# A change to a kernel

A Trainium2 kernel in raw Bass. Each change is traced through the code before it is run; then its result is given, and at the end why.

## The inputs

From the reference program:

~~~python
kernel_name = 'mk_flamingo_gated_d1_seqx_r8_024e00'
~~~

The reference program's inputs, by name, type and shape:

~~~text
x: float32 [32, 56, 128]
ctx_1024: float32 [32, 1500, 128]
g_xattn: float32 [1]
g_ffn: float32 [1]
L0_xattn_Wq: float32 [128, 1024]
L0_xattn_Wk: float32 [128, 1024]
L0_xattn_Wv: float32 [128, 1024]
L0_xattn_Wo: float32 [1024, 128]
L0_ffn_gamma1: float32 [128]
L0_ffn_Wq: float32 [128, 128]
L0_ffn_bq: float32 [128]
L0_ffn_Wdown: float32 [128, 64]
L0_ffn_bdown: float32 [64]
L0_ffn_Wup: float32 [64, 256]
L0_ffn_bup: float32 [256]
L0_ffn_Wo: float32 [128, 128]
L0_ffn_bo: float32 [128]
L0_ffn_gamma2: float32 [128]
L0_ffn_Wg: float32 [128, 8]
L0_ffn_bg: float32 [8]
L0_ffn_We: float32 [8, 128, 128]
~~~

## The kernel

This version passes the check below. Parts that the changes do not touch are left out, as marked.

~~~python
from contextlib import ExitStack
import numpy as np
import concourse.bass as bass
from concourse import mybir
ALU = mybir.AluOpType
ACT = mybir.ActivationFunctionType
AX = mybir.AxisListType
F32 = mybir.dt.float32
BF16 = mybir.dt.bfloat16
S = 56
D = 128
NP = 16
G = 64
TG = G + S
T = 2 * S
GT = 2 * T
DK = 64
C = 8
NT = 14
FH = 16
FD = 8
E = 8
L = 64
HP = 6
NC = 2
WARM_UP = 7
HIDE = -1e30
LN_EPS = 1e-5
RMS_EPS = 1e-6
COL_G1, COL_G2, COL_GATES, COL_WQ, COL_WO, COL_WG, COL_BQ, COL_BO, COL_BG, COLS = 0, 1, 2, 4, 132, 260, 268, 396, 524, 532
def first_step(f):
    return (128 * (f + 1) + T - 1) // T
TILE_AT = {first_step(f): f for f in range(NT)}
LAST_STEP = first_step(NT - 1) + 2
def fills_before(s):
    return 12 + 2 * (s - 2) + 2 * min(s - 2, 12)
def build(nc, xp, x_t, ctx2, ctx_t, wq, wk, wv_t, wo, fw, fup, fdn, fwe, out):
    with ExitStack() as stack:
        def sb(name, shape, dt=F32):
            return stack.enter_context(nc.sbuf_tensor(name, shape, dt))
        def two(name, shape, dt=F32):
            return [sb(f"{name}_{i}", shape, dt) for i in range(2)]
        def sem(name):
            return stack.enter_context(nc.semaphore(name))
        ps_a = stack.enter_context(nc.psum_tensor("ps_a", [128, 2, 512], F32))
        ps_b = stack.enter_context(nc.psum_tensor("ps_b", [128, 2, 512], F32))
        ps_c = stack.enter_context(nc.psum_tensor("ps_c", [128, 2, 512], F32))
        ps_e = stack.enter_context(nc.psum_tensor("ps_e", [128, 2, 512], F32))
# ... lines 49 to 56 left out
        xT = sb("xT", [128, NP * T])
        cT = sb("cT", [128, NP * T])
        ctx_sb = sb("ctx_sb", [128, 2 * NP, D])
        wq_sb = sb("wq_sb", [128, C, 128])
        wqc = sb("wqc", [128, C, 128])
        wk_sb = sb("wk_sb", [128, C, 128])
        wvt_sb = sb("wvt_sb", [128, C, D])
        wo_sb = sb("wo_sb", [128, C, D])
        m_sb = sb("m_sb", [128, C, 2, D])
# ... lines 66 to 74 left out
        gates = sb("gates", [128, 2])
        st1 = sb("st1", [128, NP, 6])
        mv1 = sb("mv1", [128, NP, 2])
        ve1 = sb("ve1", [128, NP])
        rstd1 = sb("rstd1", [128, NP])
        qT = two("qT", [128, C, GT])
        kT = two("kT", [128, C, GT])
        nmax = two("nmax", [128, 2, C], BF16)
        probs = two("probs", [128, C, 2, G])
        psums = two("psums", [128, C, 2])
        prinv = two("prinv", [128, C, 2])
        probsT = two("probsT", [128, C, T])
        zT = two("zT", [128, C, 2, T])
        x1T = sb("x1T", [128, NP * T])
        exb = [sb(f"exb_{i}", [128, E + 2, D]) for i in range(3)]
        st2 = two("st2", [128, 6])
# ... lines 91 to 133 left out
        a_full = (s["a0_full"], s["a1_full"])
        stored = (s["stored0"], s["stored1"])
        a_free = (s["a0_free"], s["a1_free"])
        def score_banks(p):
            return ps_c if p == 1 else ps_b
        block = stack.enter_context(nc.Block())
        @block.sync
        def _(sp):
            sp.dma_start(wk_sb[:, 0:4, :], wk[:, 0:512].rearrange("d (c f) -> d c f", c=4)).then_inc(s["wk0_in"], 16)
            sp.dma_start(cT[:, 0:GT], ctx_t[:, 0:GT]).then_inc(s["cT0_in"], 16)
            sp.dma_start(wq_sb[:, 0:4, :], wq[:, 0:512].rearrange("d (c f) -> d c f", c=4)).then_inc(s["wq0_in"], 16)
            sp.dma_start(xp_sb[:, 0:2, :], xp[:, 0:2, :]).then_inc(s["xp0_in"], 16)
            sp.dma_start(wvt_sb[:, :, :], wv_t.rearrange("(c p) d -> p c d", c=C)).then_inc(s["wvt_in"], 16)
            sp.dma_start(wo_sb[:, :, :], wo.rearrange("(c p) f -> p c f", c=C)).then_inc(s["wo_in"], 16)
            sp.dma_start(ctx_sb[:, 0:4, :], ctx2[:, 0:4, :]).then_inc(s["ctx0_in"], 16)
            sp.dma_start(xT[:, GT:], x_t[:, GT:]).then_inc(s["xT_in"], 16)
            sp.dma_start(cT[:, GT:], ctx_t[:, GT:]).then_inc(s["cT_in"], 16)
            sp.dma_start(fw_sb[:, :], fw).then_inc(s["fw_in"], 16)
            sp.dma_start(fup_sb[0:L + 1, :], fup).then_inc(s["fup_in"], 16)
            sp.dma_start(fdn_sb[0:L, :], fdn).then_inc(s["fdn_in"], 16)
            sp.dma_start(xp_sb[:, 2:NP, :], xp[:, 2:NP, :]).then_inc(s["xp_in"], 16)
            sp.dma_start(fwe_sb[:, :, :], fwe.rearrange("e d f -> d e f")).then_inc(s["fwe_in"], 16)
            sp.dma_start(ctx_sb[:, 4:8, :], ctx2[:, 4:8, :]).then_inc(s["ctx1_in"], 16)
            sp.dma_start(ctx_sb[:, 8:16, :], ctx2[:, 8:16, :]).then_inc(s["ctx2_in"], 16)
            sp.dma_start(ctx_sb[:, 16:32, :], ctx2[:, 16:32, :]).then_inc(s["ctx3_in"], 16)
            for f in range(NT):
                sp.wait_ge(s["out_ready"], f + 1)
                sp.dma_start(out[f * 128:(f + 1) * 128, :], out_sb[f % 2][:, :]).then_inc(stored[f % 2], 16)
            for b in range(2):
                sp.wait_ge(stored[b], 8 * NT)
        @block.gpsimd
        def _(pool):
# ... lines 166 to 181 left out
            def row_scales(lo, hi, n):
                pool.wait_ge(s["moments1"], hi)
                nc.gpsimd.tensor_scalar(ve1[:, lo:hi], mv1[:, lo:hi, 1], LN_EPS, float(DK), ALU.add, ALU.mult).then_inc(s["var1"], 1)
                pool.wait_ge(s["var1"], n)
                nc.gpsimd.tensor_tensor(rstd1[:, lo:hi], ve1[:, lo:hi], minus_half[:, lo:hi], ALU.pow).then_inc(s["rstd1_ready"], 1)
            def norm(p):
                pool.wait_ge(s["prinv_ready"], p + 1)
                pr = probs[p % 2]
                nc.gpsimd.tensor_tensor(pr[0:TG, NC:C, :, 0:S], pr[0:TG, NC:C, :, 0:S],
                                        prinv[p % 2][0:TG, NC:C, :].unsqueeze(3).to_broadcast([TG, C - NC, 2, S]),
                                        ALU.mult).then_inc(s["norm_pool"], 1)
# ... lines 193 to 232 left out
            def first_scale(f):
                pool.wait_ge(s["moments2"], f + 1)
                nc.gpsimd.tensor_scalar(ve2[f % 2][:, 0:1], mv2[f % 2][:, 1:2], LN_EPS, 1.0, ALU.add, ALU.mult)
                nc.gpsimd.tensor_scalar(ve2[f % 2][:, 1:2], mv2[f % 2][:, 1:2], 1 + RMS_EPS, LN_EPS * RMS_EPS,
                                        ALU.mult, ALU.add).then_inc(s["var2"], 1)
                pool.wait_ge(s["var2"], f + 1)
                nc.gpsimd.tensor_tensor(rstd2[f % 2][:, :], ve2[f % 2][:, :], minus_half[:, 0:2], ALU.pow).then_inc(s["rstd2_ready"], 1)
# ... lines 240 to 261 left out
        def _(act):
            act.dma_start(wk_sb[:, 4:8, :], wk[:, 512:1024].rearrange("d (c f) -> d c f", c=4)).then_inc(s["wk1_in"], 16)
            act.dma_start(xT[:, 0:GT], x_t[:, 0:GT]).then_inc(s["xT0_in"], 16)
            act.dma_start(wq_sb[:, 4:8, :], wq[:, 512:1024].rearrange("d (c f) -> d c f", c=4)).then_inc(s["wq1_in"], 16)
            act.wait_ge(s["consts"], 1)
            nc.scalar.activation(junk[:, 0:1], minus_half[:, 0:1], ACT.Exp)
            def project(dst, k, n):
                b = 1 - k % 2
                act.wait_ge(a_full[b], n)
                nc.scalar.copy(dst[:, 2 * k:2 * k + 2, :],
                               ps_a[:, b, 0:2 * GT].rearrange("p (c t) -> p c t", c=2)).then_inc(a_free[b], 1)
            def project_last(dst, k, n, ready):
                b = 1 - k % 2
                act.wait_ge(a_full[b], n)
                nc.scalar.copy(dst[:, 2 * k:2 * k + 2, :],
                               ps_a[:, b, 0:2 * GT].rearrange("p (c t) -> p c t", c=2)).then_inc(a_free[b], 1)
                act.wait_ge(a_free[b], n)
                act.sem_inc(s[ready], 1)
            def mixed(p, bt, n):
                z = zT[p % 2]
                for r in range(2):
                    act.wait_ge(a_full[r], n)
                    nc.scalar.copy(z[:, :, r, bt * S:(bt + 1) * S],
                                   ps_a[:, r, 0:C * S].rearrange("p (c q) -> p c q", c=C)).then_inc(a_free[r], 1)
            def exps(p):
                act.wait_ge(s["shifted"], p + 1)
                act.wait_ge(s["rstd1_ready"], 1 if p < 2 else 2)
                nc.scalar.activation(probs[p % 2][0:TG, :, :, 0:S].rearrange("p c r k -> p r c k"),
                                     score_banks(p)[0:TG, :, 0:C * S].rearrange("p r (c k) -> p r c k", c=C), ACT.Exp,
                                     scale=rstd1[0:TG, p:p + 1]).then_inc(s["probs_exp"], 1)
            def turned_probs(p):
                for half, done in enumerate(("p_lo", "p_hi")):
                    act.wait_ge(s[done], p + 1)
                    nc.scalar.copy(
                        probsT[p % 2][:, half * 4:(half + 1) * 4, :].rearrange("p c (b q) -> p c b q", b=2),
                        score_banks(p)[:, half, :].rearrange("p (c b q) -> p c b q", c=4, b=2)[:, :, :, 0:S]).then_inc(s["pT_ready"], 1)
            def x1_copy(f):
                act.wait_ge(s["f1_made"], f + 1)
                if f >= 3:
                    act.wait_ge(s["out_ready"], f - 2)
                nc.scalar.copy(exb[f % 3][:, E + 1, :], ps_e[:, f % 2, 0:D]).then_inc(s["x1_copied"], 1)
            def kv_copy(f):
                act.wait_ge(s["qkv_ready"], f + 1)
                nc.scalar.copy(ps_e[:, f % 2, 2 * D:4 * D], fqkv[f % 2][:, D:3 * D]).then_inc(s["kv_copied"], 1)
            def head_exps(f):
                act.wait_ge(s["lshift_ready"], f + 1)
                nc.scalar.activation(e_sb[f % 2][:, :, :].rearrange("p h g -> p (h g)"), ps_e[:, f % 2, 0:2 * D], ACT.Exp,
                                     scale=float(FD) ** -0.5).then_inc(s["e_ready"], 1)
            def o_copy(f):
                act.wait_ge(s["o_turned"], f + 1)
                nc.scalar.copy(oT[f % 2][:, :], ps_c[:, 0, 0:128]).then_inc(s["oT_ready"], 1)
            def squares(f):
                act.wait_ge(s["x2_ready"], f + 1)
                nc.scalar.activation(junk[:, :], x2[f % 2][:, :], ACT.Square, accum_out=ssq[f % 2][:, :]).then_inc(s["ssq_ready"], 1)
                nc.scalar.activation(exb[f % 3][:, E, :], x2[f % 2][:, :], ACT.Copy, scale=gates[:, 1:2])
            def x2_copy(f):
                act.wait_ge(s["x2_turned"], f + 1)
                nc.scalar.copy(x2T[f % 2][:, :], ps_c[:, 0, 128:256]).then_inc(s["x2T_ready"], 1)
            def gate_exps(f):
                act.wait_ge(s["gmax_ready"], f + 1)
                nc.scalar.activation(gexp[f % 2][:, :], glog[f % 2][:, :], ACT.Exp, bias=gmax[f % 2][:, :],
                                     accum_out=gsum[f % 2][:, :]).then_inc(s["gexp_ready"], 1)
            def experts(f):
                act.wait_ge(s["gate_ready"], f + 1)
                for e in range(E):
                    if e % 4 == 0:
                        act.wait_ge(s["experts_made"], 2 * f + 1 + e // 4)
                    last = nc.scalar.activation(exb[f % 3][:, e, :], ps_c[:, e // 4, (e % 4) * D:(e % 4 + 1) * D],
                                                ACT.Copy, scale=gate[f % 2][:, e:e + 1])
                last.then_inc(s["experts_ready"], 1)
            def project_all(dst, n):
                for k in range(4):
                    b = 1 - k % 2
                    act.wait_ge(a_full[b], n + k // 2)
                    nc.scalar.copy(dst[:, 2 * k:2 * k + 2, :],
                                   ps_a[:, b, 0:2 * GT].rearrange("p (c t) -> p c t", c=2)).then_inc(a_free[b], 1)
            project_all(kT[0], 1)
            act.wait_ge(s["wq_centred"], 1)
            nc.scalar.copy(wqc[:, 0:4, :], ps_e[:, 0, :].rearrange("p (c f) -> p c f", c=4)).then_inc(s["wqc_copied_act"], 1)
            project_all(qT[0], 3)
            exps(0)
            exps(1)
            act.wait_ge(s["fw_in"], 16)
            nc.scalar.activation(gates[:, :], fw_sb[:, COL_GATES:COL_GATES + 2], ACT.Tanh).then_inc(s["gates_ready"], 1)
            project_all(qT[1], 5)
            turned_probs(0)
            mixed(0, 0, 7)
            turned_probs(1)
            mixed(0, 1, 8)
            for k in range(2):
                act.wait_ge(a_full[1 - k], 9)
                nc.scalar.copy(kT[1][:, 2 * k:2 * k + 2, :],
                               ps_a[:, 1 - k, 0:2 * GT].rearrange("p (c t) -> p c t", c=2)).then_inc(a_free[1 - k], 1)
            mixed(1, 0, 10)
            for k in range(2, 4):
                act.wait_ge(a_full[3 - k], 11)
                nc.scalar.copy(kT[1][:, 2 * k:2 * k + 2, :],
                               ps_a[:, 3 - k, 0:2 * GT].rearrange("p (c t) -> p c t", c=2)).then_inc(a_free[3 - k], 1)
            mixed(1, 1, 12)
            for t in range(2, LAST_STEP + 1):
                fa, fb, fc = (TILE_AT.get(t - k) for k in range(3))
                n = fills_before(t)
                more = t // 2 + 1 < NP // 2
                dst = (qT, kT)[t % 2][(t // 2 + 1) % 2]
                if fc is not None:
                    o_copy(fc)
                if t < NP:
                    exps(t)
                if fc is not None:
                    squares(fc)
                    x2_copy(fc)
                if more:
                    project(dst, 0, n + 1)
                    project(dst, 1, n + 1)
                if fb is not None:
                    head_exps(fb)
                if fa is not None:
                    x1_copy(fa)
                if more:
                    project(dst, 2, n + 2)
                    project(dst, 3, n + 2)
                    n += 2
                if fc is not None:
                    gate_exps(fc)
                if t < NP:
                    turned_probs(t)
                    mixed(t, 0, n + 1)
                if fc is not None:
                    experts(fc)
                if fa is not None:
                    kv_copy(fa)
                if t < NP:
                    mixed(t, 1, n + 2)
        @block.vector
        def _(dve):
            for i in range(2):
                nc.vector.memset(probs[i][:, :, :, S:G], 0.0).then_inc(s["pads_zeroed"], 1)
            def rows(lo, hi):
                for p in range(lo, hi):
                    ins = nc.vector.bn_stats(st1[:, p, :], xp_sb[:, p, :])
                return ins
            def score_max(p):
                dve.wait_ge(s["scores_made"], p + 1)
                nc.vector.tensor_reduce(nmax[p % 2][0:TG, :, :], score_banks(p)[0:TG, :, 0:C * S].rearrange("p r (c k) -> p r c k", c=C),
                                        AX.X, ALU.max, negate=True).then_inc(s["nmax_ready"], 1)
            def prob_sums(p):
                dve.wait_ge(s["probs_exp"], p + 1)
                nc.vector.tensor_reduce(psums[p % 2][0:TG, :, :], probs[p % 2][0:TG, :, :, 0:S], AX.X, ALU.add).then_inc(s["psum_ready"], 1)
            def norm(p):
                dve.wait_ge(s["psum_ready"], p + 1)
                nc.vector.reciprocal(prinv[p % 2][0:TG, :, :], psums[p % 2][0:TG, :, :]).then_inc(s["prinv_ready"], 1)
                dve.wait_ge(s["prinv_ready"], p + 1)
                pr = probs[p % 2]
                nc.vector.tensor_tensor(pr[0:TG, 0:NC, :, 0:S], pr[0:TG, 0:NC, :, 0:S],
                                        prinv[p % 2][0:TG, 0:NC, :].unsqueeze(3).to_broadcast([TG, NC, 2, S]),
                                        ALU.mult).then_inc(s["norm_dve"], 1)
            def new_x1(p):
                dve.wait_ge(s["y_made"], p + 1)
                nc.vector.scalar_tensor_tensor(out=x1T[:, p * T:(p + 1) * T], in0=ps_a[:, 0, 0:T], scalar=gates[:, 0:1],
                                               in1=xT[:, p * T:(p + 1) * T], op0=ALU.mult, op1=ALU.add).then_inc(s["x1T_ready"], 1)
            def tile_stats(f):
                dve.wait_ge(s["x1_copied"], f + 1)
                nc.vector.bn_stats(st2[f % 2][:, :], exb[f % 3][:, E + 1, :]).then_inc(s["stats2"], 1)
                dve.wait_ge(s["stats2"], f + 1)
                nc.vector.bn_aggr(mv2[f % 2][:, :], st2[f % 2][:, :]).then_inc(s["moments2"], 1)
            def scaled_qkv(f):
                dve.wait_ge(s["rstd2_ready"], f + 1)
                nc.vector.scalar_tensor_tensor(out=fqkv[f % 2][:, :], in0=ps_e[:, f % 2, D:4 * D], scalar=rstd2[f % 2][:, 1:2],
                                               in1=bias[:, :], op0=ALU.mult, op1=ALU.add).then_inc(s["qkv_ready"], 1)
            def products(f):
                dve.wait_ge(s["kv_copied"], f + 1)
                nc.vector.tensor_tensor(
                    prod1[:, HP:FH, :, :],
                    ps_e[:, f % 2, 2 * D:3 * D].rearrange("p (g d) -> p g d", g=FH).unsqueeze(1).to_broadcast([128, FH - HP, FH, FD]),
                    fqkv[f % 2][:, HP * FD:D].rearrange("p (h d) -> p h d", h=FH - HP).unsqueeze(2).to_broadcast([128, FH - HP, FH, FD]),
                    ALU.mult).then_inc(s["prod1_ready"], 1)
            def logits(f):
                dve.wait_ge(s["prod1_ready"], f + 1)
                dve.wait_ge(s["prod1_pool"], f + 1)
                nc.vector.tensor_reduce(ps_e[:, f % 2, 0:2 * D].rearrange("p (h g) -> p h g", h=FH), prod1[:, :, :, :],
                                        AX.X, ALU.add).then_inc(s["logit_ready"], 1)
            def shifted_logits(f):
                lg = ps_e[:, f % 2, 0:2 * D].rearrange("p (h g) -> p h g", h=FH)
                dve.wait_ge(s["logit_ready"], f + 1)
                nc.vector.tensor_reduce(lmax[f % 2][:, :], lg, AX.X, ALU.max).then_inc(s["lmax_ready"], 1)
                dve.wait_ge(s["lmax_ready"], f + 1)
                nc.vector.tensor_tensor(lg, lg, lmax[f % 2][:, :].unsqueeze(2).to_broadcast([128, FH, FH]),
                                        ALU.subtract).then_inc(s["lshift_ready"], 1)
# ... lines 450 to 467 left out
            def new_x2(f):
                dve.wait_ge(s["o_made"], f + 1)
                dve.wait_ge(s["ub_ready"], f + 1)
                nc.vector.tensor_tensor(x2[f % 2][:, :], ps_c[:, 1, 0:D], ub_sb[f % 2][:, :], ALU.add).then_inc(s["x2_ready"], 1)
            def gate_logits(f):
                dve.wait_ge(s["glog_made"], f + 1)
                dve.wait_ge(s["r2_ready"], f + 1)
                nc.vector.scalar_tensor_tensor(out=glog[f % 2][:, :], in0=ps_c[:, 1, 256:256 + E], scalar=r2[f % 2][:, :],
                                               in1=fw_sb[:, COL_BG:COL_BG + E], op0=ALU.mult, op1=ALU.add).then_inc(s["glog_ready"], 1)
                dve.wait_ge(s["glog_ready"], f + 1)
                nc.vector.tensor_reduce(gmax[f % 2][:, :], glog[f % 2][:, :], AX.X, ALU.max, negate=True).then_inc(s["gmax_ready"], 1)
            def gate_sum(f):
                dve.wait_ge(s["gexp_ready"], f + 1)
                nc.vector.reciprocal(ginv[f % 2][:, :], gsum[f % 2][:, :]).then_inc(s["ginv_ready"], 1)
# ... lines 482 to 491 left out
            for r in range(2):
                dve.wait_ge(s["m_made"], 1 + r)
                nc.vector.tensor_copy(m_sb[:, 0:4, r, :], ps_e[:, r, :].rearrange("p (c f) -> p c f", c=4)).then_inc(s["m_copied"], 1)
            prob_sums(0)
            norm(0)
            prob_sums(1)
            norm(1)
            for r in range(2):
                dve.wait_ge(s["m_made"], 3 + r)
                nc.vector.tensor_copy(m_sb[:, 4:8, r, :], ps_e[:, r, :].rearrange("p (c f) -> p c f", c=4)).then_inc(s["m_copied"], 1)
            dve.wait_ge(s["fup_in"], 16)
            nc.vector.tensor_copy(bdb[0:L + 1, :], fup_sb[0:L + 1, 2 * D:2 * D + 1].to_broadcast([L + 1, 128])).then_inc(s["bdb_ready"], 1)
# ... lines 504 to 508 left out
            dve.wait_ge(s["up_made"], 1)
            nc.vector.tensor_scalar(w1[:, D:3 * D], ps_e[:, 0, 0:2 * D], fw_sb[:, COL_G1:COL_G1 + 1], None, ALU.mult).then_inc(s["w1_ready"], 1)
            dve.wait_ge(s["up_made"], 2)
            nc.vector.tensor_copy(bias[:, D:3 * D], ps_e[:, 1, 0:2 * D]).then_inc(s["bias_copied"], 1)
# ... lines 513 to 517 left out
            for p in range(2, NP):
                ins = nc.vector.bn_aggr(mv1[:, p, :], st1[:, p, :])
            ins.then_inc(s["moments1"], 13)
            dve.wait_ge(s["fwe_in"], 16)
            nc.vector.tensor_scalar(fwe_sb[:, :, :], fwe_sb[:, :, :], fw_sb[:, COL_G2:COL_G2 + 1], None, ALU.mult).then_inc(s["experts_scaled"], 1)
            dve.wait_ge(s["gates_ready"], 1)
            new_x1(0)
            for t in range(2, LAST_STEP + 1):
                fa, fb, fc = (TILE_AT.get(t - k) for k in range(3))
                if fb is not None:
# ... lines 528 to 533 left out
                    new_x2(fc)
                if fb is not None:
                    shifted_logits(fb)
                if t <= NP:
                    new_x1(t - 1)
                if t < NP:
                    prob_sums(t)
                    norm(t)
# ... lines 542 to 555 left out
        def _(pe):
            pe.wait_ge(s["consts"], 2)
            for _n in range(WARM_UP):
                nc.tensor.matmul(ps_b[:, 0, 0:128], ident[:, :], ident[:, :], start=True, stop=True)
            def mm(o, lhsT, rhs, start=True, stop=True):
                return nc.tensor.matmul(o, lhsT, rhs, start=start, stop=stop, skip_group_check=True)
            def project(w, src, g, k, n):
                b = 1 - k % 2
                if n > 1:
                    pe.wait_ge(a_free[b], n - 1)
                for j in range(2):
                    ins = mm(ps_a[:, b, j * GT:(j + 1) * GT], w[:, 2 * k + j, :], src[:, g * GT:(g + 1) * GT])
                ins.then_inc(a_full[b], 1)
            def scores(p):
                banks, q, k, t0 = score_banks(p), qT[p // 2 % 2], kT[p // 2 % 2], p % 2 * T
                if p >= 2:
                    pe.wait_ge(s["pT_ready"], 2 * p)
                for r in range(2):
                    mm(banks[0:TG, r, 0:C * S], ident_b[0:TG, 0:TG], hide_b[0:TG, :, :].rearrange("p c k -> p (c k)"), stop=False)
                for ch in range(C):
                    for bt, r in ((0, 0), (1, 1), (1, 0), (0, 1)):
                        t = slice(t0 + bt * S, t0 + (bt + 1) * S)
                        ins = mm(banks[bt * G:bt * G + S, r, ch * S:(ch + 1) * S], q[r * G:(r + 1) * G, ch, t],
                                 k[r * G:(r + 1) * G, ch, t], start=False, stop=False)
                ins.then_inc(s["scores_made"], 1)
            def shift(p):
                pe.wait_ge(s["nmax_ready"], p + 1)
                for r in range(2):
                    ins = mm(score_banks(p)[0:TG, r, 0:C * S], ident_b[0:TG, 0:TG],
                             nmax[p % 2][0:TG, r, :].unsqueeze(2).to_broadcast([TG, C, S]), start=False)
                ins.then_inc(s["shifted"], 1)
            def turn_probs(p):
                pe.wait_ge(s["norm_dve"], p + 1)
                pe.wait_ge(s["norm_pool"], p + 1)
                for ch in range(C):
                    ins = nc.tensor.transpose(score_banks(p)[:, ch // 4, ch % 4 * 128:ch % 4 * 128 + TG],
                                              probs[p % 2][0:TG, ch, :, :].rearrange("p r k -> p (r k)"), ident[0:TG, 0:TG])
                    if ch % 4 == 3:
                        ins.then_inc(s["p_hi" if ch // 4 else "p_lo"], 1)
            def mix(p, bt, n):
                if bt == 0:
                    pe.wait_ge(s["pT_ready"], 2 * p + 2)
                    if p >= 14:
                        pe.wait_ge(s["x1T_ready"], p)
                for r in range(2):
                    pe.wait_ge(a_free[r], n - 1)
                    mm(ps_a[:, r, 0:C * S], ctx_sb[r * G:r * G + S, 2 * p + bt, :],
                       probsT[p % 2][r * G:r * G + S, :, bt * S:(bt + 1) * S]).then_inc(a_full[r], 1)
            def new_y(p, half, n):
                if half == 0:
                    pe.wait_ge(a_free[1], n)
                    pe.wait_ge(a_free[0], n)
                for h in range(8 * half, 8 * half + 8):
                    ins = mm(ps_a[:, 0, 0:T], m_sb[:, h // 2, h % 2, :], zT[p % 2][:, h // 2, h % 2, :], start=(h == 0), stop=(h == 15))
                if half:
                    ins.then_inc(s["y_made"], 1)
            def first(f):
                if f >= 2:
                    pe.wait_ge(s["prod2_ready"], f - 1)
                mm(ps_e[:, f % 2, :], x1T[:, f * 128:(f + 1) * 128], wx[:, :]).then_inc(s["f1_made"], 1)
            def turn_o(f):
                pe.wait_ge(s["onorm_ready"], f + 1)
                if f > 0:
                    pe.wait_ge(s["experts_ready"], f)
                nc.tensor.transpose(ps_c[:, 0, 0:128], onorm[f % 2][:, :], ident[:, :]).then_inc(s["o_turned"], 1)
            def new_o(f):
                pe.wait_ge(s["oT_ready"], f + 1)
                mm(ps_c[:, 1, 0:D], oT[f % 2][:, :], fw_sb[:, COL_WO:COL_WO + D]).then_inc(s["o_made"], 1)
            def turn_x2(f):
                pe.wait_ge(s["x2_ready"], f + 1)
                nc.tensor.transpose(ps_c[:, 0, 128:256], x2[f % 2][:, :], ident[:, :]).then_inc(s["x2_turned"], 1)
            def gate_logits(f):
                pe.wait_ge(s["x2T_ready"], f + 1)
                mm(ps_c[:, 1, 256:256 + E], x2T[f % 2][:, :], fwg_sb[:, :]).then_inc(s["glog_made"], 1)
            def expert_half(f, n):
                if n == 0:
                    pe.wait_ge(s["glog_ready"], f + 1)
                mm(ps_c[:, n, :], x2T[f % 2][:, :], fwe_sb[:, n * 4:(n + 1) * 4, :].rearrange("p e f -> p (e f)")).then_inc(s["experts_made"], 1)
            def combine(half):
                for c in range(4 * half, 4 * half + 4):
                    for r in range(2):
                        ins = mm(ps_e[:, r, c % 4 * D:(c % 4 + 1) * D], wvt_sb[r * G:(r + 1) * G, c, :], wo_sb[r * G:(r + 1) * G, c, :])
                        if c % 4 == 3:
                            ins.then_inc(s["m_made"], 1)
            pe.wait_ge(s["cT0_in"], 16)
            for k in range(4):
                if k % 2 == 0:
                    pe.wait_ge(s["wk1_in" if k else "wk0_in"], 16)
                project(wk_sb, cT, 0, k, 1 + k // 2)
            pe.wait_ge(s["consts"], 4)
            for n in range(2):
                pe.wait_ge(s["wq1_in" if n else "wq0_in"], 16)
                mm(ps_e[:, n, :], cmat[:, :], wq_sb[:, 4 * n:4 * n + 4, :].rearrange("p c f -> p (c f)")).then_inc(s["wq_centred"], 1)
            pe.wait_ge(s["xT0_in"], 16)
            for k in range(4):
                if k % 2 == 0:
                    pe.wait_ge(s["wqc_copied_dve" if k else "wqc_copied_act"], 1)
                project(wqc, xT, 0, k, 3 + k // 2)
            pe.wait_ge(s["mask_ready"], 1)
            for b in range(2):
                pe.wait_ge(a_free[b], 4)
            scores(0)
            scores(1)
# ... lines 659 to 662 left out
            shift(1)
            pe.wait_ge(s["xT_in"], 16)
            for k in range(4):
                project(wqc, xT, 1, k, 5 + k // 2)
            pe.wait_ge(s["pads_zeroed"], 2)
            turn_probs(0)
            pe.wait_ge(s["m_copied"], 2)
            combine(1)
            pe.wait_ge(s["ctx0_in"], 16)
            mix(0, 0, 7)
            turn_probs(1)
            pe.wait_ge(s["m_copied"], 4)
            pe.wait_ge(s["fdn_in"], 16)
            mm(ps_e[:, 0, 0:2 * D], fdn_sb[0:L, :], fup_sb[0:L, 0:2 * D]).then_inc(s["up_made"], 1)
            pe.wait_ge(s["bdb_ready"], 1)
            mm(ps_e[:, 1, 0:2 * D], bdb[0:L + 1, :], fup_sb[0:L + 1, 0:2 * D]).then_inc(s["up_made"], 1)
            mix(0, 1, 8)
            pe.wait_ge(s["cT_in"], 16)
            project(wk_sb, cT, 1, 0, 9)
            project(wk_sb, cT, 1, 1, 9)
            mix(1, 0, 10)
            pe.wait_ge(s["w1_ready"], 1)
            mm(ps_e[:, 0, 0:3 * D], cmat[:, :], w1[:, :]).then_inc(s["wx_made"], 1)
            project(wk_sb, cT, 1, 2, 11)
            project(wk_sb, cT, 1, 3, 11)
            mix(1, 1, 12)
            new_y(0, 0, 12)
            new_y(0, 1, 12)
            for t in range(2, LAST_STEP + 1):
                fa, fc = TILE_AT.get(t), TILE_AT.get(t - 2)
                n = fills_before(t)
                more = t // 2 + 1 < NP // 2
                w, src = ((wqc, xT), (wk_sb, cT))[t % 2]
                if t < NP:
                    if t in (2, 4, 8):
                        pe.wait_ge(s[{2: "ctx1_in", 4: "ctx2_in", 8: "ctx3_in"}[t]], 16)
                    scores(t)
                if fc is not None:
                    turn_o(fc)
                if t <= NP:
                    if t == 2:
                        pe.wait_ge(s["x1T_ready"], 1)
                    new_y(t - 1, 0, n)
                if t < NP:
                    shift(t)
                if fc is not None:
                    new_o(fc)
                if t <= NP:
                    new_y(t - 1, 1, n)
                if fc is not None:
                    turn_x2(fc)
                if more:
                    project(w, src, t // 2 + 1, 0, n + 1)
                    pe.wait_ge(s["x1T_ready"], t)
                    project(w, src, t // 2 + 1, 1, n + 1)
                if fc is not None:
                    gate_logits(fc)
                if fa is not None:
                    if fa == 0:
                        pe.wait_ge(s["wx_ready"], 1)
                        pe.wait_ge(s["bias_copied"], 1)
                    pe.wait_ge(s["x1T_ready"], t)
                    first(fa)
                if more:
                    project(w, src, t // 2 + 1, 2, n + 2)
                    project(w, src, t // 2 + 1, 3, n + 2)
                    n += 2
                if t < NP:
                    turn_probs(t)
                if fc is not None:
                    if fc == 0:
                        pe.wait_ge(s["experts_scaled"], 1)
                    expert_half(fc, 0)
                if t < NP:
                    mix(t, 0, n + 1)
                if fc is not None:
                    expert_half(fc, 1)
                if t < NP:
                    mix(t, 1, n + 2)
def kernel(**inputs):
    import concourse.bacc as bacc
    from concourse.bass_utils import run_bass_kernel_spmd
    def rows(a, n):
        return np.ascontiguousarray(np.broadcast_to(np.asarray(a).reshape(1, -1), (n, np.asarray(a).size)))
    i = {k: np.asarray(v) for k, v in inputs.items()}
    x = i["x"]
    ctx = i["ctx_1024"][:, :S, :]
    xp = np.zeros((2, G, NP, D), np.float32)
    xp[:, :S] = x.reshape(NP, 2, S, D).transpose(1, 2, 0, 3)
    ctx2 = np.zeros((2, G, 2 * NP, D), np.float32)
    ctx2[:, :S] = ctx.transpose(1, 0, 2)
    col = lambda a: a.reshape(-1, 1)
    fw = np.concatenate([
        col(i["L0_ffn_gamma1"]), col(i["L0_ffn_gamma2"]), rows(i["g_xattn"], D), rows(i["g_ffn"], D),
        i["L0_ffn_Wq"], i["L0_ffn_Wo"], i["L0_ffn_Wg"], rows(i["L0_ffn_bq"], D), rows(i["L0_ffn_bo"], D),
        rows(i["L0_ffn_bg"], D)], axis=1)
    up = np.concatenate([i["L0_ffn_Wup"], rows(i["L0_ffn_bup"], 1)], axis=0).reshape(L + 1, FH, 2, FD)
    down_b = np.concatenate([col(i["L0_ffn_bdown"]), np.ones((1, 1), np.float32)], axis=0)
    fup = np.concatenate([up[:, :, 0, :].reshape(L + 1, D), up[:, :, 1, :].transpose(0, 2, 1).reshape(L + 1, D), down_b], axis=1)
    laid = {
        "xp": xp.reshape(128, NP, D), "x_t": x.reshape(-1, D).T, "ctx2": ctx2.reshape(128, 2 * NP, D),
        "ctx_t": ctx.reshape(-1, D).T, "wq": i["L0_xattn_Wq"], "wk": i["L0_xattn_Wk"], "wv_t": i["L0_xattn_Wv"].T,
        "wo": i["L0_xattn_Wo"], "fw": fw, "fup": fup, "fdn": i["L0_ffn_Wdown"].T, "fwe": i["L0_ffn_We"],
    }
    nc = bacc.Bacc("TRN2", target_bir_lowering=False, num_devices=1)
    arrays, args = {}, []
    for name, a in laid.items():
        a = np.ascontiguousarray(a)
        arrays[f"in_{name}"] = a
        args.append(nc.dram_tensor(f"in_{name}", a.shape, mybir.dt.from_np(a.dtype), kind="ExternalInput").ap())
    out = nc.dram_tensor("out", (NP * T, D), F32, kind="ExternalOutput").ap()
    build(nc, *args, out)
    r = run_bass_kernel_spmd(nc, [arrays], core_ids=[0])
    return r.results[0]["out"].reshape(x.shape)
~~~

## The check

Each version is built for the chip and then run in the instruction-level simulator with its race detector on. The run must end, and the outputs must be finite and agree with the reference within bounds. A version can fail by a data race, a semaphore race, a deadlock, NaN or inf, wrong values, a read of memory that it has not written, or a refusal by the build. The simulator fills memory that was never written with NaN and refuses most reads of bytes that still belong to an earlier tile. The race detector takes semaphore waits and drains, with what follows from them, as order. Queue order serves between TensorE's matmuls and transposes, except in the row-tile case below; on another engine it does not order a compute instruction's write after an earlier compute instruction's read, whatever the distance. It also counts as data races, when nothing orders them, two engines on one PSUM bank and 32-partition quadrant, reads included; two matmuls from different row tiles of one tiling mode into one bank and quadrant; and two Pool instructions in which different Q7 cores both read or both write the same 16 partitions, the cores being counted from each operand's start partition. A wait on an engine's compute instruction covers its earlier compute instructions. Most reads of SBUF or PSUM bytes last written under another tensor's name are refused, padding included.

## Change 1, to the kernel above

~~~diff
--- before.py
+++ after.py
@@ -28,12 +28,55 @@
 LN_EPS = 1e-5
 RMS_EPS = 1e-6
 COL_G1, COL_G2, COL_GATES, COL_WQ, COL_WO, COL_WG, COL_BQ, COL_BO, COL_BG, COLS = 0, 1, 2, 4, 132, 260, 268, 396, 524, 532
-def first_step(f):
-    return (128 * (f + 1) + T - 1) // T
-TILE_AT = {first_step(f): f for f in range(NT)}
-LAST_STEP = first_step(NT - 1) + 2
-def fills_before(s):
-    return 12 + 2 * (s - 2) + 2 * min(s - 2, 12)
+Y_RUNS = [(0, 2), (2, 2), (4, 2), (6, 2), (8, 2)] + [(p, 1) for p in range(10, NP)]
+RUN_AT = {p + n: k for k, (p, n) in enumerate(Y_RUNS)}
+RUN_OF = {q: k for k, (p, n) in enumerate(Y_RUNS) for q in range(p, p + n)}
+def tiles_at():
+    at, step = {}, 0
+    for f in range(NT):
+        p, n = Y_RUNS[RUN_OF[(128 * (f + 1) - 1) // T]]
+        step = max(step + 1, p + n)
+        at[step] = f
+    return at
+TILE_AT = tiles_at()
+LAST_STEP = max(TILE_AT) + 2
+LAST_RUN = {f: RUN_OF[(128 * (f + 1) - 1) // T] for f in range(NT)}
+PROJECT_AT = {t: [(k, t // 2 + 1, n) for k in "qk" for n in range(4)] for t in range(3, NP - 2, 2)}
+def bank_uses():
+    uses, count, runs = {}, [0, 0], [0]
+    def fill(name, b):
+        count[b] += 1
+        uses[name] = (b, count[b], runs[0] if b == 0 else 0)
+    def projections(kind, g, which=range(4)):
+        for k in which:
+            fill((kind, g, k), 1 - k % 2)
+    def mixes(p, bt):
+        for r in range(2):
+            fill(("z", p, bt, r), r)
+    projections("k", 0)
+    projections("q", 0)
+    projections("q", 1)
+    mixes(0, 0)
+    mixes(0, 1)
+    projections("k", 1, (0, 1))
+    mixes(1, 0)
+    projections("k", 1, (2, 3))
+    mixes(1, 1)
+    for t in range(2, LAST_STEP + 1):
+        if t in RUN_AT:
+            uses["y", RUN_AT[t]] = tuple(count)
+            runs[0] += 1
+        for kind, g, k in PROJECT_AT.get(t, ()):
+            projections(kind, g, (k,))
+        if t < NP:
+            mixes(t, 0)
+            mixes(t, 1)
+    return uses
+USES = bank_uses()
+def project_parts(t):
+    fills = PROJECT_AT.get(t, [])
+    n = (0, 0) if t in RUN_AT else (3, 6)
+    return fills[:n[0]], fills[n[0]:n[1]], fills[n[1]:]
 def build(nc, xp, x_t, ctx2, ctx_t, wq, wk, wv_t, wo, fw, fup, fdn, fwe, out):
     with ExitStack() as stack:
         def sb(name, shape, dt=F32):
@@ -78,13 +121,13 @@
         ve1 = sb("ve1", [128, NP])
         rstd1 = sb("rstd1", [128, NP])
         qT = two("qT", [128, C, GT])
-        kT = two("kT", [128, C, GT])
+        kT = sb("kT", [128, C, GT])
         nmax = two("nmax", [128, 2, C], BF16)
         probs = two("probs", [128, C, 2, G])
         psums = two("psums", [128, C, 2])
         prinv = two("prinv", [128, C, 2])
         probsT = two("probsT", [128, C, T])
-        zT = two("zT", [128, C, 2, T])
+        zT = two("zT", [128, C, 2, GT])
         x1T = sb("x1T", [128, NP * T])
         exb = [sb(f"exb_{i}", [128, E + 2, D]) for i in range(3)]
         st2 = two("st2", [128, 6])
@@ -265,23 +308,19 @@
             act.dma_start(wq_sb[:, 4:8, :], wq[:, 512:1024].rearrange("d (c f) -> d c f", c=4)).then_inc(s["wq1_in"], 16)
             act.wait_ge(s["consts"], 1)
             nc.scalar.activation(junk[:, 0:1], minus_half[:, 0:1], ACT.Exp)
-            def project(dst, k, n):
-                b = 1 - k % 2
+            def project(kind, g, k):
+                b, n, _ = USES[kind, g, k]
+                dst = qT[g % 2] if kind == "q" else kT
                 act.wait_ge(a_full[b], n)
+                if kind == "k" and k == 0 and g:
+                    act.wait_ge(s["scores_made"], 2 * g)
                 nc.scalar.copy(dst[:, 2 * k:2 * k + 2, :],
                                ps_a[:, b, 0:2 * GT].rearrange("p (c t) -> p c t", c=2)).then_inc(a_free[b], 1)
-            def project_last(dst, k, n, ready):
-                b = 1 - k % 2
-                act.wait_ge(a_full[b], n)
-                nc.scalar.copy(dst[:, 2 * k:2 * k + 2, :],
-                               ps_a[:, b, 0:2 * GT].rearrange("p (c t) -> p c t", c=2)).then_inc(a_free[b], 1)
-                act.wait_ge(a_free[b], n)
-                act.sem_inc(s[ready], 1)
-            def mixed(p, bt, n):
-                z = zT[p % 2]
+            def mixed(p, bt):
+                z, q0 = zT[p // 2 % 2], p % 2 * T + bt * S
                 for r in range(2):
-                    act.wait_ge(a_full[r], n)
-                    nc.scalar.copy(z[:, :, r, bt * S:(bt + 1) * S],
+                    act.wait_ge(a_full[r], USES["z", p, bt, r][1])
+                    nc.scalar.copy(z[:, :, r, q0:q0 + S],
                                    ps_a[:, r, 0:C * S].rearrange("p (c q) -> p c q", c=C)).then_inc(a_free[r], 1)
             def exps(p):
                 act.wait_ge(s["shifted"], p + 1)
@@ -321,77 +360,70 @@
                 act.wait_ge(s["gmax_ready"], f + 1)
                 nc.scalar.activation(gexp[f % 2][:, :], glog[f % 2][:, :], ACT.Exp, bias=gmax[f % 2][:, :],
                                      accum_out=gsum[f % 2][:, :]).then_inc(s["gexp_ready"], 1)
-            def experts(f):
-                act.wait_ge(s["gate_ready"], f + 1)
-                for e in range(E):
-                    if e % 4 == 0:
-                        act.wait_ge(s["experts_made"], 2 * f + 1 + e // 4)
-                    last = nc.scalar.activation(exb[f % 3][:, e, :], ps_c[:, e // 4, (e % 4) * D:(e % 4 + 1) * D],
+            def experts(f, half):
+                if half == 0:
+                    act.wait_ge(s["gate_ready"], f + 1)
+                act.wait_ge(s["experts_made"], 2 * f + 1 + half)
+                for e in range(4 * half, 4 * half + 4):
+                    last = nc.scalar.activation(exb[f % 3][:, e, :], ps_c[:, half, e % 4 * D:(e % 4 + 1) * D],
                                                 ACT.Copy, scale=gate[f % 2][:, e:e + 1])
-                last.then_inc(s["experts_ready"], 1)
-            def project_all(dst, n):
-                for k in range(4):
-                    b = 1 - k % 2
-                    act.wait_ge(a_full[b], n + k // 2)
-                    nc.scalar.copy(dst[:, 2 * k:2 * k + 2, :],
-                                   ps_a[:, b, 0:2 * GT].rearrange("p (c t) -> p c t", c=2)).then_inc(a_free[b], 1)
-            project_all(kT[0], 1)
+                if half:
+                    last.then_inc(s["experts_ready"], 1)
+            for k in range(4):
+                project("k", 0, k)
             act.wait_ge(s["wq_centred"], 1)
             nc.scalar.copy(wqc[:, 0:4, :], ps_e[:, 0, :].rearrange("p (c f) -> p c f", c=4)).then_inc(s["wqc_copied_act"], 1)
-            project_all(qT[0], 3)
+            for k in range(4):
+                project("q", 0, k)
             exps(0)
             exps(1)
             act.wait_ge(s["fw_in"], 16)
             nc.scalar.activation(gates[:, :], fw_sb[:, COL_GATES:COL_GATES + 2], ACT.Tanh).then_inc(s["gates_ready"], 1)
-            project_all(qT[1], 5)
+            for k in range(4):
+                project("q", 1, k)
             turned_probs(0)
-            mixed(0, 0, 7)
+            mixed(0, 0)
             turned_probs(1)
-            mixed(0, 1, 8)
-            for k in range(2):
-                act.wait_ge(a_full[1 - k], 9)
-                nc.scalar.copy(kT[1][:, 2 * k:2 * k + 2, :],
-                               ps_a[:, 1 - k, 0:2 * GT].rearrange("p (c t) -> p c t", c=2)).then_inc(a_free[1 - k], 1)
-            mixed(1, 0, 10)
-            for k in range(2, 4):
-                act.wait_ge(a_full[3 - k], 11)
-                nc.scalar.copy(kT[1][:, 2 * k:2 * k + 2, :],
-                               ps_a[:, 3 - k, 0:2 * GT].rearrange("p (c t) -> p c t", c=2)).then_inc(a_free[3 - k], 1)
-            mixed(1, 1, 12)
+            mixed(0, 1)
+            project("k", 1, 0)
+            project("k", 1, 1)
+            mixed(1, 0)
+            project("k", 1, 2)
+            project("k", 1, 3)
+            mixed(1, 1)
             for t in range(2, LAST_STEP + 1):
                 fa, fb, fc = (TILE_AT.get(t - k) for k in range(3))
-                n = fills_before(t)
-                more = t // 2 + 1 < NP // 2
-                dst = (qT, kT)[t % 2][(t // 2 + 1) % 2]
+                early, middle, late = project_parts(t)
                 if fc is not None:
                     o_copy(fc)
+                for fill in early:
+                    project(*fill)
                 if t < NP:
                     exps(t)
+                for fill in middle:
+                    project(*fill)
                 if fc is not None:
                     squares(fc)
                     x2_copy(fc)
-                if more:
-                    project(dst, 0, n + 1)
-                    project(dst, 1, n + 1)
                 if fb is not None:
                     head_exps(fb)
+                for fill in late:
+                    project(*fill)
                 if fa is not None:
                     x1_copy(fa)
-                if more:
-                    project(dst, 2, n + 2)
-                    project(dst, 3, n + 2)
-                    n += 2
                 if fc is not None:
                     gate_exps(fc)
                 if t < NP:
                     turned_probs(t)
-                    mixed(t, 0, n + 1)
-                if fc is not None:
-                    experts(fc)
+                    mixed(t, 0)
+                if fc is not None:
+                    experts(fc, 0)
+                if t < NP:
+                    mixed(t, 1)
+                if fc is not None:
+                    experts(fc, 1)
                 if fa is not None:
                     kv_copy(fa)
-                if t < NP:
-                    mixed(t, 1, n + 2)
         @block.vector
         def _(dve):
             for i in range(2):
@@ -415,10 +447,11 @@
                 nc.vector.tensor_tensor(pr[0:TG, 0:NC, :, 0:S], pr[0:TG, 0:NC, :, 0:S],
                                         prinv[p % 2][0:TG, 0:NC, :].unsqueeze(3).to_broadcast([TG, NC, 2, S]),
                                         ALU.mult).then_inc(s["norm_dve"], 1)
-            def new_x1(p):
-                dve.wait_ge(s["y_made"], p + 1)
-                nc.vector.scalar_tensor_tensor(out=x1T[:, p * T:(p + 1) * T], in0=ps_a[:, 0, 0:T], scalar=gates[:, 0:1],
-                                               in1=xT[:, p * T:(p + 1) * T], op0=ALU.mult, op1=ALU.add).then_inc(s["x1T_ready"], 1)
+            def new_x1(k):
+                p, n = Y_RUNS[k]
+                dve.wait_ge(s["y_made"], k + 1)
+                nc.vector.scalar_tensor_tensor(out=x1T[:, p * T:(p + n) * T], in0=ps_a[:, 0, 0:n * T], scalar=gates[:, 0:1],
+                                               in1=xT[:, p * T:(p + n) * T], op0=ALU.mult, op1=ALU.add).then_inc(s["x1T_ready"], 1)
             def tile_stats(f):
                 dve.wait_ge(s["x1_copied"], f + 1)
                 nc.vector.bn_stats(st2[f % 2][:, :], exb[f % 3][:, E + 1, :]).then_inc(s["stats2"], 1)
@@ -521,7 +554,6 @@
             dve.wait_ge(s["fwe_in"], 16)
             nc.vector.tensor_scalar(fwe_sb[:, :, :], fwe_sb[:, :, :], fw_sb[:, COL_G2:COL_G2 + 1], None, ALU.mult).then_inc(s["experts_scaled"], 1)
             dve.wait_ge(s["gates_ready"], 1)
-            new_x1(0)
             for t in range(2, LAST_STEP + 1):
                 fa, fb, fc = (TILE_AT.get(t - k) for k in range(3))
                 if fb is not None:
@@ -534,8 +566,8 @@
                     new_x2(fc)
                 if fb is not None:
                     shifted_logits(fb)
-                if t <= NP:
-                    new_x1(t - 1)
+                if t in RUN_AT:
+                    new_x1(RUN_AT[t])
                 if t < NP:
                     prob_sums(t)
                     norm(t)
@@ -559,15 +591,20 @@
                 nc.tensor.matmul(ps_b[:, 0, 0:128], ident[:, :], ident[:, :], start=True, stop=True)
             def mm(o, lhsT, rhs, start=True, stop=True):
                 return nc.tensor.matmul(o, lhsT, rhs, start=start, stop=stop, skip_group_check=True)
-            def project(w, src, g, k, n):
-                b = 1 - k % 2
+            def free_bank(b, n, runs):
                 if n > 1:
                     pe.wait_ge(a_free[b], n - 1)
+                if runs:
+                    pe.wait_ge(s["x1T_ready"], runs)
+            def project(kind, g, k):
+                w, src = (wqc, xT) if kind == "q" else (wk_sb, cT)
+                b, n, runs = USES[kind, g, k]
+                free_bank(b, n, runs)
                 for j in range(2):
                     ins = mm(ps_a[:, b, j * GT:(j + 1) * GT], w[:, 2 * k + j, :], src[:, g * GT:(g + 1) * GT])
                 ins.then_inc(a_full[b], 1)
             def scores(p):
-                banks, q, k, t0 = score_banks(p), qT[p // 2 % 2], kT[p // 2 % 2], p % 2 * T
+                banks, q, k, t0 = score_banks(p), qT[p // 2 % 2], kT, p % 2 * T
                 if p >= 2:
                     pe.wait_ge(s["pT_ready"], 2 * p)
                 for r in range(2):
@@ -592,24 +629,27 @@
                                               probs[p % 2][0:TG, ch, :, :].rearrange("p r k -> p (r k)"), ident[0:TG, 0:TG])
                     if ch % 4 == 3:
                         ins.then_inc(s["p_hi" if ch // 4 else "p_lo"], 1)
-            def mix(p, bt, n):
+            def mix(p, bt):
                 if bt == 0:
                     pe.wait_ge(s["pT_ready"], 2 * p + 2)
-                    if p >= 14:
-                        pe.wait_ge(s["x1T_ready"], p)
                 for r in range(2):
-                    pe.wait_ge(a_free[r], n - 1)
+                    free_bank(*USES["z", p, bt, r])
                     mm(ps_a[:, r, 0:C * S], ctx_sb[r * G:r * G + S, 2 * p + bt, :],
                        probsT[p % 2][r * G:r * G + S, :, bt * S:(bt + 1) * S]).then_inc(a_full[r], 1)
-            def new_y(p, half, n):
+            def new_y(k, half):
+                p, n = Y_RUNS[k]
                 if half == 0:
-                    pe.wait_ge(a_free[1], n)
-                    pe.wait_ge(a_free[0], n)
+                    for b in range(2):
+                        pe.wait_ge(a_free[b], USES["y", k][b])
+                    if k:
+                        pe.wait_ge(s["x1T_ready"], k)
                 for h in range(8 * half, 8 * half + 8):
-                    ins = mm(ps_a[:, 0, 0:T], m_sb[:, h // 2, h % 2, :], zT[p % 2][:, h // 2, h % 2, :], start=(h == 0), stop=(h == 15))
+                    ins = mm(ps_a[:, 0, 0:n * T], m_sb[:, h // 2, h % 2, :], zT[p // 2 % 2][:, h // 2, h % 2, p % 2 * T:(p % 2 + n) * T],
+                             start=(h == 0), stop=(h == 15))
                 if half:
                     ins.then_inc(s["y_made"], 1)
             def first(f):
+                pe.wait_ge(s["x1T_ready"], LAST_RUN[f] + 1)
                 if f >= 2:
                     pe.wait_ge(s["prod2_ready"], f - 1)
                 mm(ps_e[:, f % 2, :], x1T[:, f * 128:(f + 1) * 128], wx[:, :]).then_inc(s["f1_made"], 1)
@@ -641,7 +681,7 @@
             for k in range(4):
                 if k % 2 == 0:
                     pe.wait_ge(s["wk1_in" if k else "wk0_in"], 16)
-                project(wk_sb, cT, 0, k, 1 + k // 2)
+                project("k", 0, k)
             pe.wait_ge(s["consts"], 4)
             for n in range(2):
                 pe.wait_ge(s["wq1_in" if n else "wq0_in"], 16)
@@ -650,7 +690,7 @@
             for k in range(4):
                 if k % 2 == 0:
                     pe.wait_ge(s["wqc_copied_dve" if k else "wqc_copied_act"], 1)
-                project(wqc, xT, 0, k, 3 + k // 2)
+                project("q", 0, k)
             pe.wait_ge(s["mask_ready"], 1)
             for b in range(2):
                 pe.wait_ge(a_free[b], 4)
@@ -663,70 +703,61 @@
             shift(1)
             pe.wait_ge(s["xT_in"], 16)
             for k in range(4):
-                project(wqc, xT, 1, k, 5 + k // 2)
+                project("q", 1, k)
             pe.wait_ge(s["pads_zeroed"], 2)
             turn_probs(0)
             pe.wait_ge(s["m_copied"], 2)
             combine(1)
             pe.wait_ge(s["ctx0_in"], 16)
-            mix(0, 0, 7)
+            mix(0, 0)
             turn_probs(1)
             pe.wait_ge(s["m_copied"], 4)
             pe.wait_ge(s["fdn_in"], 16)
             mm(ps_e[:, 0, 0:2 * D], fdn_sb[0:L, :], fup_sb[0:L, 0:2 * D]).then_inc(s["up_made"], 1)
             pe.wait_ge(s["bdb_ready"], 1)
             mm(ps_e[:, 1, 0:2 * D], bdb[0:L + 1, :], fup_sb[0:L + 1, 0:2 * D]).then_inc(s["up_made"], 1)
-            mix(0, 1, 8)
+            mix(0, 1)
             pe.wait_ge(s["cT_in"], 16)
-            project(wk_sb, cT, 1, 0, 9)
-            project(wk_sb, cT, 1, 1, 9)
-            mix(1, 0, 10)
+            project("k", 1, 0)
+            project("k", 1, 1)
+            mix(1, 0)
             pe.wait_ge(s["w1_ready"], 1)
             mm(ps_e[:, 0, 0:3 * D], cmat[:, :], w1[:, :]).then_inc(s["wx_made"], 1)
-            project(wk_sb, cT, 1, 2, 11)
-            project(wk_sb, cT, 1, 3, 11)
-            mix(1, 1, 12)
-            new_y(0, 0, 12)
-            new_y(0, 1, 12)
+            project("k", 1, 2)
+            project("k", 1, 3)
+            mix(1, 1)
             for t in range(2, LAST_STEP + 1):
-                fa, fc = TILE_AT.get(t), TILE_AT.get(t - 2)
-                n = fills_before(t)
-                more = t // 2 + 1 < NP // 2
-                w, src = ((wqc, xT), (wk_sb, cT))[t % 2]
+                fa, fc, run = TILE_AT.get(t), TILE_AT.get(t - 2), RUN_AT.get(t)
+                early, middle, late = project_parts(t)
                 if t < NP:
                     if t in (2, 4, 8):
                         pe.wait_ge(s[{2: "ctx1_in", 4: "ctx2_in", 8: "ctx3_in"}[t]], 16)
                     scores(t)
                 if fc is not None:
                     turn_o(fc)
-                if t <= NP:
-                    if t == 2:
-                        pe.wait_ge(s["x1T_ready"], 1)
-                    new_y(t - 1, 0, n)
+                if run is not None:
+                    new_y(run, 0)
+                for fill in early:
+                    project(*fill)
                 if t < NP:
                     shift(t)
                 if fc is not None:
                     new_o(fc)
-                if t <= NP:
-                    new_y(t - 1, 1, n)
+                if run is not None:
+                    new_y(run, 1)
+                for fill in middle:
+                    project(*fill)
                 if fc is not None:
                     turn_x2(fc)
-                if more:
-                    project(w, src, t // 2 + 1, 0, n + 1)
-                    pe.wait_ge(s["x1T_ready"], t)
-                    project(w, src, t // 2 + 1, 1, n + 1)
-                if fc is not None:
-                    gate_logits(fc)
+                for fill in late:
+                    project(*fill)
                 if fa is not None:
                     if fa == 0:
                         pe.wait_ge(s["wx_ready"], 1)
                         pe.wait_ge(s["bias_copied"], 1)
-                    pe.wait_ge(s["x1T_ready"], t)
                     first(fa)
-                if more:
-                    project(w, src, t // 2 + 1, 2, n + 2)
-                    project(w, src, t // 2 + 1, 3, n + 2)
-                    n += 2
+                if fc is not None:
+                    gate_logits(fc)
                 if t < NP:
                     turn_probs(t)
                 if fc is not None:
@@ -734,11 +765,11 @@
                         pe.wait_ge(s["experts_scaled"], 1)
                     expert_half(fc, 0)
                 if t < NP:
-                    mix(t, 0, n + 1)
+                    mix(t, 0)
                 if fc is not None:
                     expert_half(fc, 1)
                 if t < NP:
-                    mix(t, 1, n + 2)
+                    mix(t, 1)
 def kernel(**inputs):
     import concourse.bacc as bacc
     from concourse.bass_utils import run_bass_kernel_spmd
~~~

### Trace

1. The hunks, in order:
   - Constants: `Y_RUNS`, `RUN_AT`, `RUN_OF`, `tiles_at`, `PROJECT_AT`, `bank_uses`, `project_parts` replace `first_step` and `fills_before`.
   - Buffers: `kT` becomes one tensor; each `zT` doubles its last dimension to GT = 224.
   - ACT: `project` and `mixed` take their counts from `USES`; `experts(f, half)` is split; `project_last` and `project_all` go; the loop is reordered and `kv_copy` moves last.
   - DVE: `new_x1(k)` works per run; the early `new_x1(0)` goes.
   - PE: `free_bank`, `project`, `mix`, `new_y` per run; `first` waits on `LAST_RUN`; the early `new_y(0)` goes; `first` moves before `gate_logits`.

2. Tables by hand. The runs are five pairs, then p = 10..15 singly. `RUN_AT` is 2:0, 4:1, 6:2, 8:3, 10:4, 11:5, ..., 16:10. Tile f=0 ends in sequence 127//112 = 1, run 0, step 2. f=1 ends in 2, run 1, step 4; f=2 ends in 3, same run, pushed to step 5. Then f=3 is at 6, 4 at 7, 5 at 8, 6 at 9, 7 at 10, 8 at 11, and f=13 at 16. LAST_STEP is 18, as before. Each step holds at most one tile; the gap is at step 3 where it was at step 9.

3. Fill counts. k0, q0, q1 give (2,2), (4,4), (6,6), so `pe.wait_ge(a_free[b], 4)` before `scores(0)` still means q0. Mixes of p=0 give 7 and 8, k1 first half 9, mix(1,0) 10, k1 second half 11, mix(1,1) 12. The literals removed were 7, 8, 9, 10, 11, 12, so these agree. At t=2 the mixes are 13 and 14; at t=3 q0 is bank 1 number 15. ACT, PE and `bank_uses` all take the fills in the order q0..q3, k0..k3, mixes, with y first on PE.

4. Does `scores(2)` read `kT` group 1 before its copies land, now that `new_y(0, 0, 12)` with its two `a_free` waits is gone? `scores(2)` itself waits only `pT_ready >= 4`, which ACT posts before the k1 copies. But `mix(1, 1)` runs first on PE and `free_bank` waits `a_free[0] >= 11` and `a_free[1] >= 11`; numbers 11 are exactly the copies of k=3 and k=2. Closed by that wait.

5. Single `kT`, middle trips. At t=3, g=2, so the k=0 copy waits `scores_made >= 4`, meaning scores(3), the last reader of group 1. For t=13, g=7, the wait is 14. k=1..3 follow on ACT, and their `a_full` comes from matmuls later on PE than `scores(t)`. The reader `scores(4)` waits `pT_ready >= 8`, posted by `turned_probs(3)`, which ACT runs after early, middle and late copies of step 3. Both directions are ordered. `qT[g % 2]` is safe likewise: group 2 overwrites slot 0 at t=3 after an `a_full` issued behind scores(3).

6. `zT`. mixed(p) writes `zT[p // 2 % 2]` columns `p%2*112 + bt*56` for 56; two sequences fill 0..223. Run 0 at t=2 reads all 224 of slot 0 after `a_free >= 12` on both banks, so all copies of p=0 and 1 have landed. Slot 0 is next written by mixed(4), which waits an `a_full` from a mix issued after both y halves. Run 5 (p=10) at t=11 reads slot 1 columns 0..111; mixed(11) writes 112..223. Run 6 at t=12 reads slot 1, mixed(12) writes slot 0. No stale or unwritten column is read.

7. PSUM bank `ps_a[:, 0]`. y takes n*T = 224 fp32, 896 bytes of 2 KiB. Does anyone enter the bank before DVE has read y? Every bank-0 fill after run k carries runs = k+1 and waits `x1T_ready >= k+1`. At t=2 that is mix(2,0) r=0 with 1; at t=11 it is q1 with 6; at t=16 nothing follows. Before y, `a_free[0]` covers the ACT reads. On run steps `project_parts` puts all fills late, so none splits the open accumulation of y between half 0 and half 1. On steps 3, 5, 7, 9 there is no y. The Trainium skill says a `first_mm` write clears the whole bank's bits, so this separation matters and it holds.

8. Deadlock on t=3, 5, 7, 9. PE: scores, turn_o, q0 q1 q2, shift, new_o, q3 k0 k1, turn_x2, k2 k3, first. ACT: o_copy, q0 q1 q2, exps, q3 k0 k1, squares, x2_copy, head_exps, k2 k3, x1_copy. q2 needs the q0 copy, which needs only o_copy before it; exps needs shift, issued after q2. k1 needs the q3 copy, after exps. k2 needs k0's copy, before squares. No backward dependency appears. On t=11 and 13 the late q1 waits DVE `new_x1(5)`, which follows `new_x2(fc)` (needs new_o, earlier on PE) and `shifted_logits(fb)` (needs the previous step's kv_copy). ACT reaches late after x2_copy and head_exps, both reachable.

9. `first` before `gate_logits(fc)`: can DVE's `gate_logits` stand ahead of the `new_x1` that `first` needs? DVE prints `new_x2(fc)`, then `shifted_logits(fb)`, then `new_x1`; gate_logits needs x2 through PE's turn_x2, and its call is not between the printed ones. At t=4, `first(1)` waits `x1T_ready >= 2`, run 1 in that same step. f=2 at t=5 also wants 2, already posted. Every tile's 128 columns are in its last run or earlier. No cycle.

10. `experts`. Half 0 reads `ps_c` bank 0 after `experts_made >= 2f+1`, half 1 bank 1 after 2f+2; the PE write of half 1 goes to another bank than ACT's half-0 read. mixed(t,1) between them waits PE's mix(t,1), behind expert_half(fc,1), which waits nothing itself. `turn_o` of the next tile waits `experts_ready`, posted at half 1 and covering half 0. `kv_copy` last in the step only delays `products` to the next step, where DVE waits `kv_copied`; mixed(t,1) needs nothing from it.

11. Other removed waits. DVE's read of `xT` is ordered through `y_made`, since PE waited `xT0_in` and `xT_in`. `m_copied >= 4` still precedes all y. `x1_copy(f)` still waits `out_ready >= f-2`; tiles f and f-3 are at least three steps apart, as before.

12. Space: `kT` gives back 7168 bytes per partition, `zT` takes 14336, net +7168. The full total cannot be formed since several tensors are in left-out lines; the large printed tensors come to about 152 KiB with this growth, `xp_sb` included. New operands are plain fp32 slices: 224 moving columns, and one PSUM tensor input in `new_x1`.

13. Left-out lines (parts of the DVE and Pool loops) go by tile numbers as far as visible and are not judged. No fault was found. The riskiest access is PE's read of the single `kT` in `scores(2)`, closed by `a_free >= 11` in `mix(1, 1)`; next is bank 0 reuse, closed by `free_bank`'s `x1T_ready` wait. The forecast is a pass, with residual doubt about SBUF space and unseen users of the changed names.

Verdict before the run: it passes the check (chance of passing: 86 in 100).

### Result

The version passed the check.

## Why change 1 passed

A near version deadlocked:

~~~text
DeadlockException: Deadlock detected!
simulate(): machine quiescent with 8 timeline(s) still parked — deadlock:
  Core 0: PE waits for ACT, ACT waits for PE.
  Core 0: PE is stuck at I-2750 (EventSemaphore, just before kernel.py:591): a0_free (Sem138) is 31 and must be >= 32. ACT I-830 (TensorCopy, kernel.py:311) would add 1, but comes 2 instructions after I-826, where ACT is stuck; 32 more instructions would add to it.
  Core 0: ACT is stuck at I-826 (TensorCopy, kernel.py:352): x2_turned (Sem188) is 2 and must be >= 3. PE I-2754 (Matmult, kernel.py:664) would add 1, but comes 3 instructions after I-2750, where PE is stuck; 11 more instructions would add to it.
[cut]
~~~

From that version to this one (the hunks that bear on the fault; 3 others are left out):

~~~diff
--- before.py
+++ after.py
@@ -74,4 +74,8 @@
     return uses
 USES = bank_uses()
+def project_parts(t):
+    fills = PROJECT_AT.get(t, [])
+    n = (0, 0) if t in RUN_AT else (3, 6)
+    return fills[:n[0]], fills[n[0]:n[1]], fills[n[1]:]
 def build(nc, xp, x_t, ctx2, ctx_t, wq, wk, wv_t, wo, fw, fup, fdn, fwe, out):
     with ExitStack() as stack:
@@ -389,13 +394,13 @@
             for t in range(2, LAST_STEP + 1):
                 fa, fb, fc = (TILE_AT.get(t - k) for k in range(3))
-                fills = PROJECT_AT.get(t, ())
+                early, middle, late = project_parts(t)
                 if fc is not None:
                     o_copy(fc)
-                for n, fill in enumerate(fills):
-                    if n == 3:
-                        break
+                for fill in early:
                     project(*fill)
                 if t < NP:
                     exps(t)
+                for fill in middle:
+                    project(*fill)
                 if fc is not None:
                     squares(fc)
@@ -403,9 +408,6 @@
                 if fb is not None:
                     head_exps(fb)
-                for n, fill in enumerate(fills):
-                    if n == 4:
-                        act.wait_ge(s["scores_made"], t + 1)
-                    if n >= 3:
-                        project(*fill)
+                for fill in late:
+                    project(*fill)
                 if fa is not None:
                     x1_copy(fa)
@@ -736,5 +738,5 @@
                 if run is not None:
                     new_y(run, 0)
-                for fill in fills[0:3]:
+                for fill in early:
                     project(*fill)
                 if t < NP:
@@ -744,9 +746,9 @@
                 if run is not None:
                     new_y(run, 1)
-                for fill in fills[3:6]:
+                for fill in middle:
                     project(*fill)
                 if fc is not None:
                     turn_x2(fc)
-                for fill in fills[6:8]:
+                for fill in late:
                     project(*fill)
                 if fa is not None:
~~~

The easiest place to break is the fill order on steps with both projections and an `fc` tile. On t = 7 and 9 PE issues q3, k0, k1 before `turn_x2(fc)`, and k1 re-uses q3's bank 0, so `free_bank` makes PE wait for q3's copy. ACT must therefore copy q3 before it blocks in `x2_copy(fc)`. `for fill in middle:` before `squares(fc)` and `x2_copy(fc)` does that, with the same `project_parts` split on both engines.

The near version copied only three fills before `exps(t)` and left q3 onward behind `head_exps(fb)`. Its message fits t = 7, the first projecting step with an `fc` (fc = 2). Bank 0 stands at 30 fills after t = 6; q1 is 31, q3 is 32, k1 is 33. PE waits for `a0_free` >= 32, q3's copy; ACT waits for `x2_turned` >= 3, `turn_x2(2)`. Each stands behind the other. The rule comes from the code: each queue runs its waits in program order.

On t = 11 and 13, `project_parts` sends all fills late. The near PE order put three fills between the halves of `new_y`; there q1 waits for an `x1T_ready` that only the second half leads to. The code implies a second deadlock, not run, since the first came earlier.

On a chip. No chip run of this version is shown, and a pass in the simulator leaves that open.

The trace in hindsight. Step 8 decided it: it runs both queues and finds that k1 needs only q3's copy, ahead of `squares`. One number there is false: "On t=11 and 13 the late q1 waits DVE `new_x1(5)`"; at t = 13 `RUN_AT` gives run 7, so it is `new_x1(7)`. The order argument is unchanged. Step 7 rightly noted the all-late split on run steps. The other counts recompute, the 7168 bytes of net growth and the 152 KiB included.

Steps 8, 9 and 13 leaned on left-out DVE and Pool lines. The pass settles the doubts on SBUF space and on unseen users of the changed names, as far as build and simulator go.

To carry over. When a change reorders work that re-uses a PSUM bank on two queues, list both queues for one step of each kind and check that every copy a fill waits for stands before any wait whose producer is issued after that fill.
